# A change to a kernel

A Trainium2 kernel in raw Bass. Each change is traced through the code before it is run; then its result is given, and at the end why.

## The inputs

From the reference program:

~~~python
kernel_name = 'mk_sandwich_d1_jaxref_r4_0d2776'
~~~

The reference program's inputs, by name, type and shape:

~~~text
L0_attn_hidden_states: float32 [1, 2048, 1024]
L0_attn_Wq: float32 [1024, 1024]
L0_attn_Wk: float32 [1024, 1024]
L0_attn_Wv: float32 [1024, 1024]
L0_attn_Wo: float32 [1024, 1024]
L0_ffn_gate_codes: int32 [2752, 1024]
L0_ffn_gate_scales: float32 [2752, 16]
L0_ffn_up_codes: int32 [2752, 1024]
L0_ffn_up_scales: float32 [2752, 16]
L0_ffn_down_codes: int32 [1024, 2752]
L0_ffn_down_scales: float32 [1024, 43]
~~~

## The kernel

This version passes the check below. Parts that the changes do not touch are left out, as marked.

~~~python
from contextlib import ExitStack
import numpy as np
import concourse.bass as bass
from concourse import mybir
from concourse.alu_op_type import AluOpType as ALU
F32 = mybir.dt.float32
F16 = mybir.dt.float16
BF16 = mybir.dt.bfloat16
I32 = mybir.dt.int32
U32 = mybir.dt.uint32
ACT = mybir.ActivationFunctionType
AX_X = mybir.AxisListType.X
P = 128
S = 2048
E = 1024
HEADS = 16
D = E // HEADS
HALF = D // 2
I = 2752
BLOCK = 64
ST = S // P
# ... lines 22 to 27 stand in the diff
UNITS = KT * GW // CH
EPS = 1e-5
# ... lines 30 to 36 stand in the diff
       0.24611230194568634, 0.33791524171829224, 0.44070982933044434, 0.5626170039176941,
       0.7229568362236023, 1.0]
ZERO_CODE = 7
# ... lines 40 to 53 left out
class Signal:
    def __init__(self, sem, credit=0):
        self.sem, self.credit = sem, credit
    def done(self, item):
        return item + 1 + self.credit
    def room(self, item):
        return item + 1
class Loads:
    def __init__(self, sems, n=1):
        self.sems, self.n = sems, n
    def done(self, use):
        return (use + 1) * (16 * self.n)
class Step:
    def __init__(self, u, turn=None):
        self.u, self.turn = u, turn
    def has(self, k, n):
        return self.turn is not None or 0 <= self.u + k < n
    def item(self, k):
        return self.u + k if self.turn is None else self.turn * 2 + (self.u + k)
    def use(self, k):
        return (self.u + k) // 2 if self.turn is None else self.turn + (self.u + k) // 2
    def slot(self, k):
        return (self.u + k) % 2
def pipeline(eng, step, before, after, n):
    lo = after + after % 2
    hi = n - before - before % 2
    for s in range(-before, lo):
        step(Step(s))
    with eng.Fori(0, (hi - lo) // 2) as turn:
        for u in range(2):
            step(Step(lo + u, turn))
    for s in range(hi, n + after):
        step(Step(s))
class Count:
    def __init__(self, sem, base=0):
        self.sem, self.at = sem, base
    def one(self):
        self.at = self.at + 1
        return 1
def build(nc, x, wq, wk, wv, wo, cos, sin, codes, scales, scales_flat, out):
    ctx = ExitStack()
    with ctx:
        def sb(name, shape, dt, c=ctx):
            return c.enter_context(nc.sbuf_tensor(name, shape, dt))
        def ps(name, shape, dt, c):
            return c.enter_context(nc.psum_tensor(name, shape, dt))
        def sem(name):
            return ctx.enter_context(nc.semaphore(name))
        def signal(name, credit=0):
            return Signal(sem(name), credit)
# ... lines 104 to 118 stand in the diff
        wfac = sb("wfac", [P, 8], F32)
        coef = sb("coef", [P, 8], F32)
        minus_half = sb("minus_half", [P, 1], F32)
        eps = sb("eps", [P, 1], F32)
        c04 = ctx.enter_context(ExitStack())
        ident = sb("ident", [P, P], F32, c04)
# ... lines 125 to 131 stand in the diff
        def powers(v, chain, a, b):
            v.tensor_scalar(p2[:, a:b], allmax[:, a:b], 2.0 ** -60, 2.0 ** 60, ALU.max, ALU.min).then_inc(chain.sem, chain.one())
            v.wait_ge(chain.sem, chain.at)
            v.tensor_single_scalar(p2[:, a:b].bitcast(U32), p2[:, a:b].bitcast(U32), 0x7F800000,
                                              ALU.bitwise_and).then_inc(chain.sem, chain.one())
            v.wait_ge(chain.sem, chain.at)
            v.reciprocal(wfac[:, a:b], p2[:, a:b]).then_inc(chain.sem, chain.one())
            v.wait_ge(chain.sem, chain.at)
            v.tensor_scalar(wfac[:, a:b], wfac[:, a:b], W_SCALE, None, ALU.mult).then_inc(chain.sem, chain.one())
# ... lines 141 to 148 left out
        c0 = ctx.enter_context(ExitStack())
# ... lines 150 to 159 left out
        with nc.Block() as block:
            @block.sync
            def _(sp):
# ... lines 163 to 168 left out
            def _(pool):
# ... lines 170 to 174 left out
                pool.affine_select(out=ident[:, :], in_=ident[:, :], compare_op=ALU.not_equal, fill=1.0,
# ... lines 176 to 178 left out
                pool.wait_ge(s_max0.sem, s_max0.done(0))
                pool.partition_all_reduce(allmax[:, V_:D_ + 1], absmax[:, V_:D_ + 1], P,
                                          bass.bass_isa.ReduceOp.max).then_inc(s_all0.sem, 1)
# ... lines 182 to 188 stand in the diff
                v.wait_ge(d_flat.sems[0], d_flat.done(0))
                for m, c in enumerate((G_, U_, D_)):
                    v.tensor_reduce(col(absmax, c), flat[:, m, :], AX_X, ALU.max,
                                               apply_absolute_value=True).then_inc(chain.sem, chain.one())
                for k in range(KT):
                    v.wait_ge(d_wv.sems[k], d_wv.done(0))
                    v.tensor_reduce(col(vmax, k), wv_f32[:, k, :], AX_X, ALU.max,
                                               apply_absolute_value=True).then_inc(chain.sem, chain.one())
# ... lines 197 to 210 left out
            def _(a):
                a.wait_ge(s_fac0.sem, s_fac0.done(0))
                for k in range(KT):
                    a.activation(wv_pair[:, 0, k, :], wv_f32[:, k, :], ACT.Copy,
                                 scale=col(wfac, V_)).then_inc(s_wvhi.sem, 1)
# ... lines 216 to 232 left out
        tp = ps("tp1", [P, 2, KT, P], F32, c1)
        vp = ps("vp", [P, 2, 2, CH], F32, c1)
        d_x = loads("d_x", 2)
        d_ws = loads("d_ws", 2, 3)
        s_c1 = sem("s_c1")
        s_h = signal("s_h", 2)
        s_wm = signal("s_wm", 2)
        s_T1 = signal("s_T1", 2)
# ... lines 241 to 248 stand in the diff
        s_fac1 = signal("s_fac1")
        s_all1 = signal("s_all1")
        CHAIN1 = 4
        with nc.Block() as block:
# ... lines 253 to 256 left out
            def _(sp):
                def step(i, it, u):
                    sp.wait_ge(s_h.sem, s_h.room(i))
                    sp.dma_start(xt[:, u, :], x_tiles[bass.ds(i, 1)].rearrange("a p e -> p (a e)")
                                 ).then_inc(d_x.sems[u], 16)
                    sp.wait_ge(s_wm.sem, s_wm.room(i))
                    for m in range(3):
                        sp.dma_start(wst[:, u, m, :], w_parts[m][bass.ds(i, 1)].rearrange("a p e -> p (a e)")
                                     ).then_inc(d_ws.sems[u], 16)
                with sp.Fori(0, ST // 2) as it:
                    for u in range(2):
                        step(it * 2 + u, it, u)
            @block.tensor
            def _(pe):
                pe.sem_inc(s_T1.sem, s_T1.credit)
                def transposes(i, u):
                    pe.wait_ge(s_h.sem, s_h.done(i))
                    pe.wait_ge(s_tlo.sem, s_tlo.room(i))
                    for k in range(KT):
                        mm = pe.transpose(tp[:, u, k, :], ht[:, u, k * P:(k + 1) * P], ident[:, :])
# ... lines 277 to 283 stand in the diff
                                mm = pe.matmul(vp[:, u, n, :], hT[:, a, k, bass.ds(i * P, P)],
                                               wv_pair[:, b, k, n * CH:(n + 1) * CH],
                                               start=(k == 0 and a == b), stop=(k == KT - 1 and a == 1))
                    mm.then_inc(s_V.sem, 1)
                transposes(0, 0)
                with pe.Fori(0, ST // 2 - 1) as it:
                    for u in range(2):
                        transposes(it * 2 + u + 1, 1 - u)
                        project(it * 2 + u, u)
# ... lines 293 to 295 left out
            @block.scalar
            def _(a):
# ... lines 298 to 319 stand in the diff
                    v.wait_ge(d_x.sems[u], d_x.done(it))
                    layernorm_stats(v, chain, (xt[:, u, 0:CH], xt[:, u, CH:E]), st1[:, u, :], s_var1)
                    v.wait_ge(d_ws.sems[u], d_ws.done(it))
                    for m in range(3):
                        mx = v.tensor_reduce(wmax[:, m, bass.ds(i, 1)], wst[:, u, m, :], AX_X, ALU.max,
                                             apply_absolute_value=True)
                    mx.then_inc(s_wm.sem, 1)
                    v.wait_ge(s_root1.sem, s_root1.done(i))
                    v.tensor_scalar(st1[:, u, 14:15], st1[:, u, 14:15], H_SCALE, None, ALU.mult).then_inc(chain.sem, chain.one())
                    v.wait_ge(chain.sem, chain.at)
                    v.wait_ge(s_T1.sem, s_T1.room(i))
                    v.tensor_scalar(ht[:, u, :], xt[:, u, :], st1[:, u, 12:13], st1[:, u, 14:15],
                                    ALU.subtract, ALU.mult).then_inc(s_h.sem, 1)
                def lo(i, u):
# ... lines 334 to 346 stand in the diff
                with v.Fori(0, ST // 2 - 1) as it:
# ... lines 348 to 357 stand in the diff
                v.wait_ge(s_all1.sem, s_all1.done(0))
                powers(v, chain, Q_, O_ + 1)
# ... lines 360 to 363 left out
            def _(pool):
                with pool.Fori(0, ST // 2) as it:
# ... lines 366 to 395 left out
        with nc.Block() as block:
            @block.sync
            def _(sp):
# ... lines 399 to 428 left out
            def _(pe):
                pe.sem_inc(s_pq.sem, s_pq.credit)
                with pe.Fori(0, KT) as t:
                    for u in range(2):
                        j = t * 2 + u
                        pe.wait_ge(s_wtlo.sem, s_wtlo.done(j))
                        for c in range(SC):
                            pe.wait_ge(s_t1.sem, s_t1.room(j * SC + c))
                            for k in range(KT):
                                for a, b in ((0, 0), (0, 1), (1, 0)):
                                    mm = pe.matmul(pq[:, c, :], wt_pair[:, u, a, k, :],
# ... lines 440 to 443 left out
            def _(a):
                a.sem_inc(s_rhi.sem, s_rhi.credit)
                def weights(t, u):
                    a.wait_ge(d_wt.sems[u], d_wt.done(t))
                    a.wait_ge(s_pq.sem, s_pq.room((t * 2 + u) * SC + SC - 1))
                    a.activation(wt_pair[:, u, 0, :, :], wt[:, u, :, :], ACT.Copy,
                                 scale=col(wfac, (Q_, K_)[u])).then_inc(s_wthi.sem, 1)
# ... lines 451 to 456 left out
                def hi(t, u, c):
                    a.wait_ge(s_r.sem, s_r.done((t * 2 + u) * SC + c))
                    if c == 0:
                        a.wait_ge(d_qk.sems[u], d_qk.done(t))
                    a.activation(r_pair[:, u, 0, c * CH:(c + 1) * CH], rot[:, c % 2, 0, :], ACT.Copy,
                                 scale=QKV_DOWN).then_inc(s_rhi.sem, 1)
# ... lines 463 to 475 left out
            def _(v):
# ... lines 477 to 484 left out
                def tile(t, u, last):
                    for c in range(SC):
# ... lines 487 to 498 left out
                        v.tensor_tensor(rot[:, c % 2, 0, :], rot[:, c % 2, 0, :], rot[:, c % 2, 1, :],
                                        ALU.add).then_inc(s_r.sem, 1)
                        v.wait_ge(s_rhi.sem, s_rhi.done(n))
                        v.scalar_tensor_tensor(out=r_pair[:, u, 1, tok], in0=rot[:, c % 2, 0, :],
                                               scalar=QKV_DOWN, in1=r_pair[:, u, 0, tok], op0=ALU.mult,
                                               op1=ALU.subtract).then_inc(s_rlo.sem, 1)
                weights(0, 0)
                with v.Fori(0, KT - 1) as t:
                    tile(t, 0, False)
                    tile(t, 1, False)
# ... lines 509 to 711 stand in the diff
        tp5 = ps("tp5", [P, KT, P], F32, c4)
        d_wo = loads("d_wo", 2)
        d_xr = loads("d_xr", 2)
        d_x1 = loads("d_x1", 2)
# ... lines 716 to 722 stand in the diff
        s_mm = signal("s_mm", 2)
        s_rs = signal("s_rs")
# ... lines 725 to 737 left out
        CHAIN4 = 8
# ... lines 739 to 745 left out
        with nc.Block() as block:
            @block.sync
            def _(sp):
# ... lines 749 to 761 left out
                def step(st):
                    if st.has(-1, ST):
                        i, u = st.item(-1), st.slot(-1)
                        sp.wait_ge(s_x1.sem, s_x1.done(i))
                        sp.dma_start(x1_dram[bass.ds(i * P, P), :], xres[:, u, :]).then_inc(d_x1.sems[u], 16)
                    if st.has(1, ST):
                        load(st)
# ... lines 769 to 772 left out
            def _(pool):
                with pool.Fori(0, ST // 2) as it:
                    for u in range(2):
                        pool.wait_ge(s_var4.sem, s_var4.done(it * 2 + u))
                        inverse_root(pool, st4[:, u, 0:16], s_eps4, s_root4, it * 2 + u)
                        pool.wait_ge(s_var5.sem, s_var5.done(it * 2 + u))
                        inverse_root(pool, st4[:, u, 16:36], s_eps5, s_root5, it * 2 + u)
            @block.tensor
            def _(pe):
                for s in (s_t4, s_mm, s_t5):
                    pe.sem_inc(s.sem, s.credit)
                pe.wait_ge(s_wolo.sem, s_wolo.done(KT - 1))
# ... lines 785 to 794 stand in the diff
                        pe.wait_ge(s_ol4.sem, s_ol4.done(i))
                        pe.wait_ge(s_ap.sem, s_ap.room(i))
                        for n in range(2):
                            for k in range(KT):
                                for a, b in ((0, 0), (0, 1), (1, 0)):
                                    mm = pe.matmul(ap4[:, u, n, :], oT[:, u, a, k, :],
                                                   wo_pair[:, b, k, n * CH:(n + 1) * CH],
                                                   start=(k == 0 and a == b), stop=(k == KT - 1 and a == 1))
                        mm.then_inc(s_mm.sem, 1)
                    if st.has(-1, ST):
                        i, u = st.item(-1), st.slot(-1)
                        pe.wait_ge(s_xn.sem, s_xn.done(i))
                        pe.wait_ge(s_xlo.sem, s_xlo.room(i))
# ... lines 808 to 814 stand in the diff
                for k in range(KT):
                    a.wait_ge(d_wo.sems[k % 2], d_wo.done(k // 2))
                    a.activation(wo_pair[:, 0, k, :], xres[:, k % 2, :], ACT.Copy,
                                 scale=col(wfac, O_)).then_inc(s_wohi.sem, 1)
                def step(st):
                    if st.has(-2, ST):
                        i = st.item(-2)
                        a.wait_ge(s_t5.sem, s_t5.done(i))
                        a.activation(xnT[:, 0, :, bass.ds(i * P, P)], tp5[:, :, :], ACT.Copy
                                     ).then_inc(s_xhi.sem, 1)
                    if st.has(1, ST):
                        i, u = st.item(1), st.slot(1)
                        a.wait_ge(s_t4.sem, s_t4.done(i))
                        a.wait_ge(s_mm.sem, s_mm.room(i))
                        a.activation(oT[:, u, 0, :, :], tp4[:, :, :], ACT.Copy).then_inc(s_ohi.sem, 1)
                    if st.has(-1, ST):
                        i, u = st.item(-1), st.slot(-1)
                        a.wait_ge(s_rs.sem, s_rs.done(i))
                        a.wait_ge(s_x1.sem, s_x1.room(i))
                        a.activation(at[:, u, :], ap4[:, u, :, :].rearrange("p n c -> p (n c)"), ACT.Identity,
                                     bias=st4[:, u, 15:16], scale=st4[:, u, 14:15]).then_inc(s_ap.sem, 1)
                pipeline(a, step, 2, 2, ST)
            @block.vector
# ... lines 838 to 856 stand in the diff
                        v.wait_ge(s_xhi.sem, s_xhi.done(i))
                        v.tensor_tensor(xnT[:, 1, :, bass.ds(i * P, P)], tp5[:, :, :],
                                        xnT[:, 0, :, bass.ds(i * P, P)], ALU.subtract).then_inc(s_xlo.sem, 1)
                    if st.has(1, ST):
                        i, u = st.item(1), st.slot(1)
# ... lines 862 to 877 stand in the diff
                        v.wait_ge(s_raw4.sem, s_raw4.done(i))
                        scaled_variance(v, s1, 1, s_var4)
                        v.wait_ge(s_root4.sem, s_root4.done(i))
                        norm_scale(v, chain, s1, 1).then_inc(s_rs.sem, 1)
                        v.wait_ge(d_xr.sems[u], d_xr.done(st.use(-1)))
                        v.wait_ge(s_ap.sem, s_ap.done(i))
                        v.tensor_tensor(xres[:, u, :], xres[:, u, :], at[:, u, :], ALU.add).then_inc(s_x1.sem, 1)
# ... lines 885 to 976 left out
        with nc.Block() as block:
            @block.sync
            def _(sp):
# ... lines 980 to 1254 left out
                def output(i):
                    v.wait_ge(d_x1l.sems[i % 2], d_x1l.done(i // 2))
                    v.wait_ge(s_yn.sem, s_yn.done(i))
                    v.tensor_tensor(x1t[:, i % 2, :], x1t[:, i % 2, :], yn[:, i % 2, :], ALU.add
                                    ).then_inc(s_out.sem, 1)
# ... lines 1260 to 1265 left out
    order = [h * D + 2 * i + odd for t in range(KT) for odd in range(2) for h in (2 * t, 2 * t + 1)
             for i in range(HALF)]
# ... lines 1268 to 1304 left out
~~~

## The check

Each version is built for the chip and then run in the instruction-level simulator with its race detector on. The run must end, and the outputs must be finite and agree with the reference within bounds. A version can fail by a data race, a semaphore race, a deadlock, NaN or inf, wrong values, a read of memory that it has not written, or a refusal by the build. The simulator fills memory that was never written with NaN and refuses most reads of bytes that still belong to an earlier tile.

## Change 1, to the kernel above

~~~diff
--- before.py
+++ after.py
@@ -22,6 +22,7 @@
 KT = E // P
 CH = 512
 SC = S // CH
+DV = D + 1
 GW = 2 * P
 NG = -(-I // GW)
 IP = NG * GW
@@ -30,7 +31,7 @@
 H_SCALE = 2.0 ** 10
 W_SCALE = 2.0 ** 14
 QKV_DOWN = 2.0 ** -20
-P_SCALE = 2.0 ** 15
+GUARD = 57344.0
 MASKED = -(2.0 ** 100)
 NF4 = [-1.0, -0.6961928009986877, -0.5250730514526367, -0.39491748809814453, -0.28444138169288635,
        -0.18477343022823334, -0.09105003625154495, 0.0, 0.07958029955625534, 0.16093020141124725,
@@ -104,15 +105,16 @@
         def loads(name, slots=1, n=1):
             return Loads([sem(f"{name}{i}") for i in range(slots)], n)
         qk_dram = nc.dram_tensor("qk_pairs", (2, HEADS, 2, D, S), F16, kind="Internal").ap()
+        m_dram = nc.dram_tensor("row_max", (2, ST, P), F16, kind="Internal").ap()
         x1_dram = nc.dram_tensor("x1_rows", (S, E), F32, kind="Internal").ap()
         region1 = sb("region1", [P, 2 * KT * S], F16)
-        region2 = sb("region2", [P, 2 * KT * S], F16)
+        region2 = sb("region2", [P, 2 * ST * HEADS * DV], F16)
         hT = region1[:, :].rearrange("p (a k s) -> p a k s", a=2, k=KT)
         o_rows = region1[:, :].bitcast(F32).rearrange("p (t e) -> p t e", t=ST)
         y_rows = region1[:, :].bitcast(F32).rearrange("p (t e) -> p t e", t=ST)
         wv_f32 = region2[:, 0:2 * KT * E].bitcast(F32).rearrange("p (k n) -> p k n", k=KT)
-        v_rows = region2[:, :].rearrange("p (t h c) -> p t h c", t=ST, h=HEADS)
-        xnT = region2[:, :].rearrange("p (a k s) -> p a k s", a=2, k=KT)
+        v_rows = region2[:, :].bitcast(F32).rearrange("p (t h c) -> p t h c", t=ST, h=HEADS)
+        xnT = region2[:, 0:2 * KT * S].rearrange("p (a k s) -> p a k s", a=2, k=KT)
         absmax = sb("absmax", [P, 8], F32)
         allmax = sb("allmax", [P, 8], F32)
         p2 = sb("p2", [P, 8], F32)
@@ -125,7 +127,6 @@
         ident_bf = sb("ident_bf", [P, P], BF16, c04)
         mask_f32 = sb("mask_f32", [P, P], F32, c04)
         mask_bf = sb("mask_bf", [P, P], BF16, c04)
-        sums = sb("sums", [P, ST, HEADS, SC], F32, c04)
         Q_, K_, O_, V_, G_, U_, D_ = range(7)
         def col(t, n):
             return t[:, n:n + 1]
@@ -182,7 +183,6 @@
             @block.vector
             def _(v):
                 chain = Count(s_c0)
-                v.memset(sums[:, :, :, :], 0.0).then_inc(chain.sem, chain.one())
                 v.wait_ge(s_id.sem, s_id.done(5))
                 v.tensor_copy(ident_bf[:, :], ident[:, :]).then_inc(chain.sem, chain.one())
                 v.tensor_copy(mask_bf[:, :], mask_f32[:, :]).then_inc(chain.sem, chain.one())
@@ -241,8 +241,7 @@
         s_thi = signal("s_thi")
         s_tlo = signal("s_tlo", 2)
         s_V = signal("s_V")
-        s_vhi = signal("s_vhi")
-        s_vlo = signal("s_vlo", 2)
+        s_vout = signal("s_vout", 2)
         s_var1 = signal("s_var1")
         s_eps1 = signal("s_eps1")
         s_root1 = signal("s_root1")
@@ -277,7 +276,7 @@
                     mm.then_inc(s_T1.sem, 1)
                 def project(i, u):
                     pe.wait_ge(s_tlo.sem, s_tlo.done(i))
-                    pe.wait_ge(s_vlo.sem, s_vlo.room(i))
+                    pe.wait_ge(s_vout.sem, s_vout.room(i))
                     for n in range(2):
                         for k in range(KT):
                             for a, b in ((0, 0), (0, 1), (1, 0)):
@@ -298,22 +297,23 @@
                 def hi(i, u):
                     a.wait_ge(s_T1.sem, s_T1.done(i))
                     a.activation(hT[:, 0, :, bass.ds(i * P, P)], tp[:, u, :, :], ACT.Copy).then_inc(s_thi.sem, 1)
-                def v_hi(i, u):
+                a.sem_inc(s_vout.sem, s_vout.credit)
+                def v_out(i, u):
                     a.wait_ge(s_V.sem, s_V.done(i))
                     a.activation(v_rows[:, bass.ds(i, 1), :, 0:D].rearrange("p a h d -> p (a h) d"),
                                  vp[:, u, :, :].rearrange("p n (h d) -> p (n h) d", d=D), ACT.Copy,
-                                 scale=QKV_DOWN).then_inc(s_vhi.sem, 1)
+                                 scale=QKV_DOWN).then_inc(s_vout.sem, 1)
                 hi(0, 0)
                 with a.Fori(0, ST // 2 - 1) as it:
                     for u in range(2):
                         hi(it * 2 + u + 1, 1 - u)
-                        v_hi(it * 2 + u, u)
+                        v_out(it * 2 + u, u)
                 hi(ST - 1, 1)
-                v_hi(ST - 2, 0)
-                v_hi(ST - 1, 1)
+                v_out(ST - 2, 0)
+                v_out(ST - 1, 1)
             @block.vector
             def _(v):
-                for s in (s_h, s_wm, s_tlo, s_vlo):
+                for s in (s_h, s_wm, s_tlo):
                     v.sem_inc(s.sem, s.credit)
                 def rows(i, it, u):
                     chain = Count(s_c1, i * CHAIN1)
@@ -334,13 +334,6 @@
                     v.wait_ge(s_thi.sem, s_thi.done(i))
                     v.tensor_tensor(hT[:, 1, :, bass.ds(i * P, P)], tp[:, u, :, :],
                                     hT[:, 0, :, bass.ds(i * P, P)], ALU.subtract).then_inc(s_tlo.sem, 1)
-                def v_lo(i, u):
-                    v.wait_ge(s_vhi.sem, s_vhi.done(i))
-                    v.scalar_tensor_tensor(
-                        out=v_rows[:, bass.ds(i, 1), :, D:2 * D].rearrange("p a h d -> p (a h) d"),
-                        in0=vp[:, u, :, :].rearrange("p n (h d) -> p (n h) d", d=D), scalar=QKV_DOWN,
-                        in1=v_rows[:, bass.ds(i, 1), :, 0:D].rearrange("p a h d -> p (a h) d"),
-                        op0=ALU.mult, op1=ALU.subtract).then_inc(s_vlo.sem, 1)
                 rows(0, 0, 0)
                 rows(1, 0, 1)
                 lo(0, 0)
@@ -348,10 +341,7 @@
                     for u in range(2):
                         rows(it * 2 + u + 2, it + 1, u)
                         lo(it * 2 + u + 1, 1 - u)
-                        v_lo(it * 2 + u, u)
                 lo(ST - 1, 1)
-                v_lo(ST - 2, 0)
-                v_lo(ST - 1, 1)
                 chain = Count(s_c1, ST * CHAIN1)
                 v.wait_ge(s_wm.sem, s_wm.done(ST - 1))
                 v.tensor_reduce(absmax[:, 0:3], wmax[:, :, :], AX_X, ALU.max).then_inc(s_fac1.sem, 1)
@@ -509,203 +499,260 @@
                 tile(KT - 1, 0, False)
                 tile(KT - 1, 1, True)
         c2.close()
-        order = [15, 3, 11, 7, 14, 2, 10, 6, 13, 1, 9, 5, 12, 0, 8, 4]
-        tiles = [(u, qt) for u in range(2) for qt in order]
-        chunks = [-(-(qt + 1) // SC) for _, qt in tiles]
-        first = [sum(chunks[:m]) for m in range(len(tiles))]
-        NT, NCH = len(tiles), sum(chunks)
-        S_RING, P_RING, T_RING, PT_RING = 5, 8, 2, 4
-        assert NCH % S_RING == NCH % P_RING == NCH % T_RING == NCH % PT_RING == 0
-        def width(m, c):
-            return min(SC, tiles[m][1] + 1 - SC * c)
-        place = [(m, c) for m in range(NT) for c in range(chunks[m])]
-        LAG_EXP, LAG_T, LAG_PV = 4, 6, 8
+        CHUNK = 2 * P
+        GROUP = 4 * CHUNK
+        NQ = S // CHUNK
+        groups3 = []
+        for m in reversed(range(NQ)):
+            pieces = [(kt, m * CHUNK, CHUNK) for kt in range(2 * m + 1)] + [(2 * m + 1, m * CHUNK + P, P)]
+            for n in range(0, len(pieces), GROUP // CHUNK):
+                groups3.append((m, n == 0, n + GROUP // CHUNK >= len(pieces), pieces[n:n + GROUP // CHUNK]))
+        NGH = len(groups3)
+        PAIR = 2 * NGH
+        items = [(qt, c) for qt in reversed(range(ST)) for c in range(-(-(qt + 1) // SC))]
+        NI = len(items)
+        NX = NI + 1
+        assert NX * 2 % 2 == 0 and NQ % 2 == 0
+        per_slot = [[] for _ in range(NGH)]
+        for k in range(NI):
+            per_slot[k * (NGH - 1) // NI].append(k)
+        XLEAD, LAG_PV, P_RING = NGH + 7, 2, 4
+        assert PAIR % P_RING == 0
+        def n0(u, g):
+            return u * NGH + g
         def slots(eng, slot):
-            def look(t, z, last):
+            last_lag = XLEAD + LAG_PV
+            def look(t, y, last):
                 def at(lag):
-                    g0 = z - lag
-                    if g0 < 0 or (last and g0 >= NCH):
+                    g0 = y - lag
+                    if g0 < 0 or (last and g0 >= PAIR):
                         return None
-                    return (t, g0, t * NCH + g0) if g0 < NCH else (t + 1, g0 - NCH, t * NCH + g0)
+                    g0, more = g0 % PAIR, g0 // PAIR
+                    return t + more, g0 // NGH, g0 % NGH
                 return at
-            for z in range(LAG_PV):
-                slot(look(0, z, False))
+            for y in range(last_lag):
+                slot(look(0, y, False))
             with eng.Fori(0, HEADS // 2 - 1) as t:
-                for z in range(LAG_PV, LAG_PV + NCH):
-                    slot(look(t, z, False))
-            for z in range(LAG_PV, LAG_PV + NCH):
-                slot(look(HEADS // 2 - 1, z, True))
+                for y in range(last_lag, last_lag + PAIR):
+                    slot(look(t, y, False))
+            for y in range(last_lag, last_lag + PAIR):
+                slot(look(HEADS // 2 - 1, y, True))
         c3 = ctx.enter_context(ExitStack())
-        q_sb = sb("q_sb", [P, 2, S], F16, c3)
-        k_sb = sb("k_sb", [P, 2, 2, S], F16, c3)
-        probs = sb("probs", [P, P_RING, CH], F32, c3)
-        pt_pair = sb("pt_pair", [P, PT_RING, 2, CH], F16, c3)
-        mx = sb("mx", [P, NT, SC], F32, c3)
-        nbias = sb("nbias", [P, NT], F32, c3)
-        o_lo = sb("o_lo", [P, 2, D], F32, c3)
-        sp_ = ps("logits", [P, S_RING, CH], F32, c3)
-        tp3 = ps("tp3", [P, T_RING, CH], F32, c3)
-        op_bank = ps("op_bank", [P, CH], F32, c3)
-        op = op_bank[:, 0:2 * D]
-        d_q = loads("d_q", 2, 5)
-        s_QK = signal("s_QK", 2 * (NCH // 2))
-        s_mx = signal("s_mx")
-        s_cm = signal("s_cm")
-        s_nb = signal("s_nb")
-        s_P = signal("s_P", S_RING)
-        s_PT = signal("s_PT", P_RING)
-        s_pthi = signal("s_pthi")
-        s_ptlo = signal("s_ptlo", T_RING)
-        s_PV = signal("s_PV", PT_RING)
-        s_olo = signal("s_olo")
-        s_o = signal("s_o", 1)
+        xq = sb("xq", [P, 2, S], F16, c3)
+        xk = sb("xk", [P, 2, S], F16, c3)
+        q1 = sb("q1", [P, 2, S], F16, c3)
+        k1 = sb("k1", [P, 2, S], F16, c3)
+        q2 = sb("q2", [P, 2, S], F16, c3)
+        k2 = sb("k2", [P, 2, S], F16, c3)
+        probs = sb("probs", [P, P_RING, GROUP], F32, c3)
+        mx = sb("mx", [P, ST, SC], F32, c3)
+        nm = sb("nm", [P, 2, ST], F32, c3)
+        m16 = sb("m16", [ST, 2, P], F16, c3)
+        rinv = sb("rinv", [P, 2, 2], F32, c3)
+        st3 = ps("st3", [P, 2, GROUP], F32, c3)
+        sx = ps("sx", [P, 2, CH], F32, c3)
+        ob = ps("ob", [P, 2, CH], F32, c3)
+        d_X = loads("d_X", 2, 3)
+        d_M = loads("d_M", 2, 6)
+        d_ms = loads("d_ms", 2)
+        s_init = signal("s_init")
+        s_X = signal("s_X")
+        s_xr = signal("s_xr", 1)
+        s_nm = signal("s_nm")
+        s_T = signal("s_T")
+        s_m = signal("s_m", 1)
+        s_S = signal("s_S", 1)
+        s_P = signal("s_P", 2)
+        s_PV = signal("s_PV", P_RING)
+        s_rv = signal("s_rv")
+        s_o = signal("s_o", 2)
         with nc.Block() as block:
             @block.sync
             def _(sp):
-                with sp.Fori(0, HEADS // 2) as t:
+                def both(which, head):
+                    return qk_dram[which, bass.ds(head, 1)].rearrange("a b r s -> (a b r) s")
+                def part(which, head, n):
+                    return qk_dram[which, bass.ds(head, 1), n].rearrange("a r s -> (a r) s")
+                def load_max(head, u):
+                    sp.dma_start(xq[:, u, :], both(0, head)).then_inc(d_X.sems[u], 16)
+                    for copy in range(2):
+                        sp.dma_start(xk[copy * D:(copy + 1) * D, u, :], part(1, head, 0)).then_inc(d_X.sems[u], 16)
+                def load_main(head, u):
+                    sp.dma_start(q1[:, u, :], both(0, head)).then_inc(d_M.sems[u], 16)
+                    for copy in range(2):
+                        sp.dma_start(k1[copy * D:(copy + 1) * D, u, :], part(1, head, 0)).then_inc(d_M.sems[u], 16)
+                    sp.dma_start(q2[0:D, u, :], part(0, head, 0)).then_inc(d_M.sems[u], 16)
+                    sp.dma_start(k2[0:D, u, :], part(1, head, 1)).then_inc(d_M.sems[u], 16)
+                def spread_max(t, u):
+                    sp.wait_ge(s_m.sem, s_m.done(t * 2 + u))
+                    sp.dma_start(m_dram[u], m16[:, u, :]).then_inc(d_ms.sems[u], 16)
+                    sp.wait_ge(d_ms.sems[u], d_ms.done(t + 1))
+                    sp.dma_start(q2[D:P, u, :], m_dram[u:u + 1].rearrange("a t p -> a (t p)").to_broadcast([D, S])
+                                 ).then_inc(d_M.sems[u], 16)
+                for u in range(2):
+                    load_max(u, u)
+                load_main(0, 0)
+                with sp.Fori(0, HEADS // 2 - 1) as t:
                     for u in range(2):
                         head = t * 2 + u
-                        sp.wait_ge(s_QK.sem, s_QK.room((head + 1) * (NCH // 2) - 1))
-                        sem_u = d_q.sems[u]
-                        sp.dma_start(q_sb[:, u, :], qk_dram[0, bass.ds(head, 1)].rearrange("a b r s -> (a b r) s")
-                                     ).then_inc(sem_u, 16)
-                        for part in range(2):
-                            for copy in range(2):
-                                sp.dma_start(k_sb[copy * D:(copy + 1) * D, u, part, :],
-                                             qk_dram[1, bass.ds(head, 1), part].rearrange("a r s -> (a r) s")
-                                             ).then_inc(sem_u, 16)
+                        spread_max(t, u)
+                        sp.wait_ge(s_T.sem, s_T.done(head))
+                        load_max(head + 2, u)
+                        sp.wait_ge(s_S.sem, s_S.room(head * NGH))
+                        load_main(head + 1, 1 - u)
+                spread_max(HEADS // 2 - 1, 0)
+                sp.wait_ge(s_S.sem, s_S.room((HEADS - 2) * NGH))
+                load_main(HEADS - 1, 1)
+                spread_max(HEADS // 2 - 1, 1)
             @block.gpsimd
             def _(pool):
-                with pool.Fori(0, HEADS // 2) as t:
-                    for m in range(NT):
-                        pool.wait_ge(s_cm.sem, s_cm.done(t * NT + m))
-                        pool.tensor_tensor(nbias[:, m:m + 1], mx[:, m, 0:1], col(coef, 0),
-                                           ALU.mult).then_inc(s_nb.sem, 1)
+                for u in range(2):
+                    pool.memset(k2[D:P, u, :], GUARD).then_inc(s_init.sem, 1)
             @block.tensor
             def _(pe):
-                for s in (s_QK, s_PT, s_PV):
+                for s in (s_S, s_PV):
                     pe.sem_inc(s.sem, s.credit)
-                def logits(t, g0, g):
-                    m, c = place[g0]
-                    (u, qt), w = tiles[m], width(m, c)
-                    if m % (NT // 2) == 0 and c == 0:
-                        pe.wait_ge(d_q.sems[u], d_q.done(t))
-                    pe.wait_ge(s_P.sem, s_P.room(g))
-                    bank = sp_[:, g0 % S_RING, 0:w * P]
-                    diagonal = c == chunks[m] - 1
-                    for part in range(2):
-                        mm = pe.matmul(bank, q_sb[:, u, qt * P:(qt + 1) * P],
-                                       k_sb[:, u, part, c * CH:c * CH + w * P],
-                                       start=(part == 0), stop=(part == 1 and not diagonal))
+                def scores(t, u, g):
+                    m, _, _, pieces = groups3[g]
+                    n = (t * 2 + u) * NGH + g
+                    if g == 0:
+                        pe.wait_ge(d_M.sems[u], d_M.done(t))
+                    pe.wait_ge(s_P.sem, s_P.room(n))
+                    c0 = 0
+                    for kt, q0, w in pieces:
+                        bank = st3[:, n0(u, g) % 2, c0:c0 + w]
+                        diagonal = kt >= 2 * m
+                        keys = slice(kt * P, (kt + 1) * P)
+                        pe.matmul(bank, k1[:, u, keys], q1[:, u, q0:q0 + w], start=True, stop=False)
+                        mm = pe.matmul(bank, k2[:, u, keys], q2[:, u, q0:q0 + w], start=False, stop=not diagonal)
+                        if diagonal:
+                            mm = pe.matmul(st3[:, n0(u, g) % 2, c0:c0 + P], mask_bf[:, :], ident_bf[:, :],
+                                           start=False, stop=True)
+                        c0 += w
+                    mm.then_inc(s_S.sem, 1)
+                def item(t, u, k):
+                    head = t * 2 + u
+                    if k == 0:
+                        pe.wait_ge(d_X.sems[u], d_X.done(t))
+                    if k == 1:
+                        pe.wait_ge(s_m.sem, s_m.room(head))
+                    else:
+                        pe.wait_ge(s_xr.sem, s_xr.room(head * NI + max(k - 1, 0)))
+                    qt, c = items[k]
+                    w = min(CH, (qt + 1) * P - c * CH)
+                    b = (u * NX + k) % 2
+                    diagonal = (qt + 1) * P - c * CH <= CH
+                    mm = pe.matmul(sx[:, b, 0:w], xq[:, u, qt * P:(qt + 1) * P], xk[:, u, c * CH:c * CH + w],
+                                   start=True, stop=not diagonal)
                     if diagonal:
-                        mm = pe.matmul(sp_[:, g0 % S_RING, (w - 1) * P:w * P], ident_bf[:, :],
-                                       mask_bf[:, :], start=False, stop=True)
-                    mm.then_inc(s_QK.sem, 1)
-                def transposes(t, g0, g):
-                    w = width(*place[g0])
-                    pe.wait_ge(s_P.sem, s_P.done(g))
-                    pe.wait_ge(s_ptlo.sem, s_ptlo.room(g))
-                    for k in range(w):
-                        mm = pe.transpose(tp3[:, g0 % T_RING, k * P:(k + 1) * P],
-                                          probs[:, g0 % P_RING, k * P:(k + 1) * P], ident[:, :])
-                    mm.then_inc(s_PT.sem, 1)
-                def times_v(t, g0, g):
-                    m, c = place[g0]
-                    u, qt = tiles[m]
-                    pe.wait_ge(s_ptlo.sem, s_ptlo.done(g))
-                    if c == 0:
-                        pe.wait_ge(s_o.sem, s_o.room(t * NT + m))
-                    for k in range(width(m, c)):
-                        kt = c * SC + k
+                        mm = pe.matmul(sx[:, b, w - P:w], ident_bf[:, :], mask_bf[:, :], start=False, stop=True)
+                    mm.then_inc(s_X.sem, 1)
+                def turn_max(t, u):
+                    head = t * 2 + u
+                    pe.wait_ge(s_nm.sem, s_nm.done(head))
+                    pe.transpose(sx[0:ST, (u * NX + NI) % 2, 0:P], nm[:, u, :], ident[:, :]).then_inc(s_T.sem, 1)
+                def times_v(t, u, g):
+                    m, first, last, pieces = groups3[g]
+                    n = (t * 2 + u) * NGH + g
+                    pe.wait_ge(s_P.sem, s_P.done(n))
+                    if first:
+                        pe.wait_ge(s_o.sem, s_o.room((t * 2 + u) * NQ + (NQ - 1 - m)))
+                    c0 = 0
+                    for kt, q0, w in pieces:
                         v_at = v_rows[:, kt, bass.ds(t * 2 + u, 1), :].rearrange("p a c -> p (a c)")
-                        v_hi_at = v_rows[:, kt, bass.ds(t * 2 + u, 1), 0:D].rearrange("p a c -> p (a c)")
-                        at = slice(k * P, (k + 1) * P)
-                        pe.matmul(op[:, :], pt_pair[:, g0 % PT_RING, 0, at], v_at,
-                                  start=(kt == 0), stop=False)
-                        mm = pe.matmul(op[:, 0:D], pt_pair[:, g0 % PT_RING, 1, at], v_hi_at,
-                                       start=False, stop=(kt == qt))
+                        for j in range(w // P):
+                            tile = (q0 + j * P - m * CHUNK) // P
+                            mm = pe.matmul(ob[:, m % 2, tile * CHUNK:tile * CHUNK + DV],
+                                           probs[:, n0(u, g) % P_RING, c0:c0 + P], v_at,
+                                           start=(first and c0 == 0), stop=(kt == 2 * m + tile),
+                                           skip_group_check=True)
+                            c0 += P
                     mm.then_inc(s_PV.sem, 1)
                 def slot(at):
-                    for lag, stage in ((0, logits), (LAG_T, transposes), (LAG_PV, times_v)):
-                        if at(lag):
-                            stage(*at(lag))
+                    x, z, w = at(0), at(XLEAD), at(XLEAD + LAG_PV)
+                    if z:
+                        scores(*z)
+                    if x:
+                        t, u, q = x
+                        for k in per_slot[q]:
+                            item(t, u, k)
+                    if w:
+                        times_v(*w)
+                    if x and x[2] == NGH - 1:
+                        turn_max(x[0], x[1])
+                pe.wait_ge(s_init.sem, s_init.done(1))
                 slots(pe, slot)
             @block.scalar
             def _(a):
                 a.sem_inc(s_P.sem, s_P.credit)
-                def exponentials(t, g0, g):
-                    m, c = place[g0]
-                    (u, qt), w = tiles[m], width(m, c)
-                    if c == 0:
-                        a.wait_ge(s_nb.sem, s_nb.done(t * NT + m))
-                    a.wait_ge(s_PT.sem, s_PT.room(g))
-                    a.activation(probs[:, g0 % P_RING, 0:w * P], sp_[:, g0 % S_RING, 0:w * P],
-                                 ACT.Exp, bias=nbias[:, m:m + 1], scale=col(coef, 0),
-                                 accum_out=sums[:, qt, bass.ds(t * 2 + u, 1), c:c + 1]
-                                 .rearrange("p a c -> p (a c)")).then_inc(s_P.sem, 1)
-                def hi(t, g0, g):
-                    w = width(*place[g0])
-                    a.wait_ge(s_PT.sem, s_PT.done(g))
-                    a.wait_ge(s_PV.sem, s_PV.room(g))
-                    a.activation(pt_pair[:, g0 % PT_RING, 0, 0:w * P], tp3[:, g0 % T_RING, 0:w * P],
-                                 ACT.Copy, scale=P_SCALE).then_inc(s_pthi.sem, 1)
-                def p_v_lo(t, g0, g):
-                    m, c = place[g0]
-                    if c == chunks[m] - 1:
-                        a.wait_ge(s_PV.sem, s_PV.done(g))
-                        a.wait_ge(s_o.sem, s_o.room(t * NT + m))
-                        a.activation(o_lo[:, m % 2, :], op[:, D:2 * D], ACT.Copy).then_inc(s_olo.sem, 1)
+                a.sem_inc(s_m.sem, s_m.credit)
+                def exponentials(t, u, g):
+                    w = sum(piece[2] for piece in groups3[g][3])
+                    n = (t * 2 + u) * NGH + g
+                    a.wait_ge(s_S.sem, s_S.done(n))
+                    a.wait_ge(s_PV.sem, s_PV.room(n))
+                    a.activation(probs[:, n0(u, g) % P_RING, 0:w], st3[:, n0(u, g) % 2, 0:w], ACT.Exp,
+                                 scale=col(coef, 0)).then_inc(s_P.sem, 1)
+                def maxima(t, u):
+                    head = t * 2 + u
+                    a.wait_ge(s_T.sem, s_T.done(head))
+                    a.wait_ge(d_ms.sems[u], d_ms.done(t))
+                    a.activation(m16[:, u, :], sx[0:ST, (u * NX + NI) % 2, 0:P], ACT.Copy,
+                                 scale=1.0 / (D * GUARD)).then_inc(s_m.sem, 1)
                 def slot(at):
-                    for lag, stage in ((LAG_EXP, exponentials), (LAG_T, hi), (LAG_PV, p_v_lo)):
-                        if at(lag):
-                            stage(*at(lag))
+                    x, z = at(0), at(XLEAD)
+                    if z:
+                        exponentials(*z)
+                    if x and x[2] == NGH - 1:
+                        maxima(x[0], x[1])
+                for u in range(2):
+                    a.sem_inc(d_ms.sems[u], 16)
                 slots(a, slot)
             @block.vector
             def _(v):
-                for s in (s_ptlo, s_o):
+                for s in (s_xr, s_o):
                     v.sem_inc(s.sem, s.credit)
-                def maximum(t, g0, g):
-                    m, c = place[g0]
-                    v.wait_ge(s_QK.sem, s_QK.done(g))
-                    v.tensor_reduce(mx[:, m, c:c + 1], sp_[:, g0 % S_RING, 0:width(m, c) * P], AX_X, ALU.max,
-                                    negate=True).then_inc(s_mx.sem, 1)
-                def tile_maximum(t, g0, g):
-                    m, c = place[g0]
-                    if c == chunks[m] - 1:
-                        v.wait_ge(s_mx.sem, s_mx.done(g))
-                        if c:
-                            v.tensor_reduce(mx[:, m, 0:1], mx[:, m, 0:c + 1], AX_X,
-                                            ALU.min).then_inc(s_cm.sem, 1)
-                        else:
-                            v.sem_inc(s_cm.sem, 1)
-                def lo(t, g0, g):
-                    w = width(*place[g0])
-                    v.wait_ge(s_pthi.sem, s_pthi.done(g))
-                    v.scalar_tensor_tensor(out=pt_pair[:, g0 % PT_RING, 1, 0:w * P],
-                                           in0=tp3[:, g0 % T_RING, 0:w * P], scalar=P_SCALE,
-                                           in1=pt_pair[:, g0 % PT_RING, 0, 0:w * P], op0=ALU.mult,
-                                           op1=ALU.subtract).then_inc(s_ptlo.sem, 1)
-                def output(t, g0, g):
-                    m, c = place[g0]
-                    u, qt = tiles[m]
-                    if c == chunks[m] - 1:
-                        v.wait_ge(s_olo.sem, s_olo.done(t * NT + m))
-                        o_at = o_rows[:, qt, bass.ds((t * 2 + u) * D, D)]
-                        v.tensor_tensor(o_at, op[:, 0:D], o_lo[:, m % 2, :], ALU.add).then_inc(s_o.sem, 1)
+                v.memset(mx[:, :, :], 2.0 ** 120).then_inc(s_init.sem, 1)
+                v.wait_ge(s_init.sem, s_init.done(2))
+                def maximum(t, u, k):
+                    qt, c = items[k]
+                    w = min(CH, (qt + 1) * P - c * CH)
+                    v.wait_ge(s_X.sem, s_X.done((t * 2 + u) * NI + k))
+                    v.tensor_reduce(mx[:, qt, c:c + 1], sx[:, (u * NX + k) % 2, 0:w], AX_X, ALU.max,
+                                    negate=True).then_inc(s_xr.sem, 1)
+                def row_maxima(t, u):
+                    head = t * 2 + u
+                    v.wait_ge(s_xr.sem, s_xr.done(head * NI + NI - 1))
+                    v.tensor_reduce(nm[:, u, :], mx[:, :, :], AX_X, ALU.min).then_inc(s_nm.sem, 1)
+                def output(t, u, g):
+                    m, _, last, _ = groups3[g]
+                    if last:
+                        tile = (t * 2 + u) * NQ + (NQ - 1 - m)
+                        b = ob[:, m % 2, :].rearrange("p (j c) -> p j c", j=2)
+                        v.wait_ge(s_PV.sem, s_PV.done((t * 2 + u) * NGH + g))
+                        v.reciprocal(rinv[:, m % 2, :].unsqueeze(2), b[:, :, D:DV]).then_inc(s_rv.sem, 1)
+                        v.wait_ge(s_rv.sem, s_rv.done(tile))
+                        v.tensor_tensor(o_rows[:, 2 * m:2 * m + 2, bass.ds((t * 2 + u) * D, D)], b[:, :, 0:D],
+                                        rinv[:, m % 2, :].unsqueeze(2).to_broadcast([P, 2, D]),
+                                        ALU.mult).then_inc(s_o.sem, 1)
                 def slot(at):
-                    for lag, stage in ((0, maximum), (LAG_PV, output), (0, tile_maximum), (LAG_T, lo)):
-                        if at(lag):
-                            stage(*at(lag))
+                    x, w = at(0), at(XLEAD + LAG_PV)
+                    if x:
+                        t, u, q = x
+                        for k in per_slot[q]:
+                            maximum(t, u, k)
+                        if per_slot[q] and per_slot[q][-1] == NI - 1:
+                            row_maxima(t, u)
+                    if w:
+                        output(*w)
                 slots(v, slot)
         c3.close()
         c4 = ctx.enter_context(ExitStack())
         wo_pair = sb("wo_pair", [P, 2, KT, E], F16, c4)
         xres = sb("xres", [P, 2, E], F32, c4)
-        on = sb("on", [P, E], F32, c4)
         oT = sb("oT", [P, 2, 2, KT, P], F16, c4)
         at = sb("at", [P, 2, E], F32, c4)
         xn = sb("xn", [P, 2, E], F32, c4)
-        rinv = sb("rinv", [P, ST, HEADS], F32, c4)
         st4 = sb("st4", [P, 2, 36], F32, c4)
         tp4 = ps("tp4", [P, KT, P], F32, c4)
         ap4 = ps("ap4", [P, 2, 2, CH], F32, c4)
@@ -716,7 +763,6 @@
         s_c4 = sem("s_c4")
         s_wohi = signal("s_wohi")
         s_wolo = signal("s_wolo", 2)
-        s_on = signal("s_on")
         s_t4 = signal("s_t4", 1)
         s_ohi = signal("s_ohi")
         s_ol4 = signal("s_ol4", 1)
@@ -785,10 +831,9 @@
                 def step(st):
                     if st.has(1, ST):
                         i = st.item(1)
-                        pe.wait_ge(s_on.sem, s_on.done(i))
                         pe.wait_ge(s_ol4.sem, s_ol4.room(i))
                         for k in range(KT):
-                            mm = pe.transpose(tp4[:, k, :], on[:, k * P:(k + 1) * P], ident[:, :])
+                            mm = pe.transpose(tp4[:, k, :], o_rows[:, i, k * P:(k + 1) * P], ident[:, :])
                         mm.then_inc(s_t4.sem, 1)
                     if st.has(0, ST):
                         i, u = st.item(0), st.slot(0)
@@ -808,7 +853,8 @@
                         for k in range(KT):
                             mm = pe.transpose(tp5[:, k, :], xn[:, u, k * P:(k + 1) * P], ident[:, :])
                         mm.then_inc(s_t5.sem, 1)
-                pipeline(pe, step, 2, 2, ST)
+                for n in range(-2, ST + 2):
+                    step(Step(n))
             @block.scalar
             def _(a):
                 a.sem_inc(s_ap.sem, s_ap.credit)
@@ -838,19 +884,11 @@
             def _(v):
                 for s in (s_wolo, s_ol4, s_x1, s_xn, s_xlo):
                     v.sem_inc(s.sem, s.credit)
-                chain = Count(s_c4)
-                v.tensor_reduce(rinv[:, :, :], sums[:, :, :, :], AX_X, ALU.add).then_inc(chain.sem, chain.one())
-                v.wait_ge(chain.sem, chain.at)
-                v.reciprocal(rinv[:, :, :], rinv[:, :, :]).then_inc(chain.sem, chain.one())
-                v.wait_ge(chain.sem, chain.at)
-                v.tensor_scalar(rinv[:, :, :], rinv[:, :, :], 1.0 / P_SCALE, None, ALU.mult).then_inc(chain.sem, chain.one())
                 for k in range(KT):
                     v.wait_ge(s_wohi.sem, s_wohi.done(k))
                     v.scalar_tensor_tensor(out=wo_pair[:, 1, k, :], in0=xres[:, k % 2, :], scalar=col(wfac, O_),
                                            in1=wo_pair[:, 0, k, :], op0=ALU.mult,
                                            op1=ALU.subtract).then_inc(s_wolo.sem, 1)
-                v.wait_ge(chain.sem, chain.at)
-                start = chain.at
                 def step(st):
                     if st.has(-2, ST):
                         i = st.item(-2)
@@ -862,16 +900,9 @@
                         v.wait_ge(s_ohi.sem, s_ohi.done(i))
                         v.tensor_tensor(oT[:, u, 1, :, :], tp4[:, :, :], oT[:, u, 0, :, :],
                                         ALU.subtract).then_inc(s_ol4.sem, 1)
-                    if st.has(2, ST):
-                        i = st.item(2)
-                        v.wait_ge(s_t4.sem, s_t4.room(i))
-                        v.tensor_tensor(on[:, :].rearrange("p (h d) -> p h d", d=D),
-                                        o_rows[:, bass.ds(i, 1), :].rearrange("p a (h d) -> p (a h) d", d=D),
-                                        rinv[:, bass.ds(i, 1), :].rearrange("p a h -> p (a h)").unsqueeze(2)
-                                        .to_broadcast([P, HEADS, D]), ALU.mult).then_inc(s_on.sem, 1)
                     if st.has(-1, ST):
                         i, u = st.item(-1), st.slot(-1)
-                        chain = Count(s_c4, i * CHAIN4 + start)
+                        chain = Count(s_c4, i * CHAIN4)
                         s1, s2 = st4[:, u, 0:16], st4[:, u, 16:36]
                         v.wait_ge(s_mm.sem, s_mm.done(i))
                         layernorm_stats(v, chain, (ap4[:, u, 0, :], ap4[:, u, 1, :]), s1, s_raw4)
~~~

### Trace

1. Hunks in order.
 - Constants: `DV = D + 1` (65) is added, and `GUARD` replaces `P_SCALE`.
 - Buffers: `m_dram` is added. `region2` grows to 2*16*16*65 halves. `v_rows` becomes an F32 view [t, h, 65]. `xnT` is sliced to its old size.
 - `sums` and its memset go.
 - Phase 1: `s_vhi`/`s_vlo` become `s_vout` (credit 2). `v_out` on ScalarE replaces the hi/lo pair.
 - Phase 3 is rewritten: scores are held transposed, with a separate maxima pass (`sx`), broadcast through `m_dram` into `q2[D:P]`. New semaphores include `s_init`, `s_X`, `s_xr`, `s_nm`, `s_T`, `s_m`, `s_S`, `d_X`, `d_M`, `d_ms`.
 - Phase 4: `on`, `rinv` and `s_on` go. PE transposes `o_rows` directly in an unrolled loop. The chain base loses `start`.

2. Space. `region1` takes 65536 B and `region2` 66560 B per partition. The six F16 tiles of phase 3 take 6*8192 = 49152, and `probs` takes 4*1024*4 = 16384. That is 197632 plus about 3 KB of small tiles, below about 208 KiB. Phase 1 gains 1024 and loses 4096 of `sums`. PSUM in phase 3: `st3` four banks, `sx` two, `ob` two, eight in all. This fits.

3. Phase 1 handshake. ScalarE does `a.sem_inc(s_vout.sem, s_vout.credit)`, so the value starts at 2. PE waits `s_vout.room(i)` = i+1. For i = 2 it needs 3, which is the first `v_out`, the reader of `vp` slot 0. The increments come from one engine only. The removed `v_lo` had no other waiter. Closed by `scale=QKV_DOWN).then_inc(s_vout.sem, 1)`.

4. Who writes column 64 of `v_rows`? `v_out` writes `v_rows[:, bass.ds(i, 1), :, 0:D]`, that is columns 0..63. `times_v` reads all 65: `v_rows[:, kt, bass.ds(t * 2 + u, 1), :]` into `ob[..., tile * CHUNK:tile * CHUNK + DV]`. `output` takes `v.reciprocal(..., b[:, :, D:DV])` as the row sum, so the column has to hold 1.0. `DV` is new, and no added line writes `D:DV`. The older F16 layout with 128 columns had no such column. F32 element t*1040 + h*65 + 64 lies in the old `wv_f32` bytes only below 8192, so for t = 0..6 it is stale weight data. For t >= 8 it is past 8320, outside both `wv_f32` and the columns `v_out` writes: no printed write reaches it, and the simulator's fill is NaN. This is a real fault and is met at the first head: m = 7 reads kt 0..15, so `times_v` reads memory that nothing has written.

5. Is anything met before that? Counts first. Pieces per m are 2m+2: 16, 14, 12, 10, 8, 6, 4, 2, in fours: 4+4+3+3+2+2+1+1 = 20 = `NGH`. `PAIR` = 40, divisible by 4. `NI` = 4*(1+2+3+4) = 40 and `NX` = 41. `per_slot` uses k*19//40, at most 18, so slot 19 holds no item and only `turn_max`. `XLEAD` = 27, and `times_v` has lag 29.

6. Initialisation of phase 3. GpSimd: `pool.memset(k2[D:P, u, :], GUARD).then_inc(s_init.sem, 1)` for u = 0, 1: two increments. VectorE: `v.memset(mx[:, :, :], 2.0 ** 120).then_inc(s_init.sem, 1)`: a third. VectorE waits `s_init.done(2)` = 3, which needs all three. PE waits `s_init.done(1)` = 2. Which two? The pool and vector memsets are on different engines, with nothing ordering one against the other. The value 2 is reached by {pool 0, pool 1} or by {vector, pool 0}. The Trainium skill says the engines run in parallel and synchronise only through semaphores, so neither set is excluded. The wait was evidently meant for the two pool memsets, but the vector increment can stand in for the second.

7. Does the data still come out ordered? PE's first read of `k2` is `scores` at y = 27, after items that waited on `s_xr`. VectorE raises `s_xr` beyond its credit only after its own wait for 3, so both pool memsets precede that read. The item waits begin needing a real increment at k = 2 (room = head*40+1+1 = 2). The data is therefore safe, but the semaphore wait itself remains one that different increments can meet. PE executes it before `slots(pe, slot)`, ahead of every matmul of the phase.

8. Other multi-source semaphore: `d_ms`. ScalarE adds 16, the DMA adds 16 per turn. ScalarE's `d_ms.done(0)` = 16 is its own credit. The DMA comes only after `s_m.done(0)`, raised by ScalarE later in its queue. SP's `done(t + 1)` = 32 at t = 0 needs both. These are ordered, unlike `s_init`.

9. Overwrites by loads. `load_max(head + 2, u)` waits `s_T.done(head)`, which follows all items of that head. `load_main(head + 1, 1 - u)` waits `s_S.room(head * NGH)`: with credit 1 that is head*20 real increments, all scores of heads below `head`, so slot 1-u is free. The broadcast into `q2[D:P]` for a head follows the same wait made when that head's main was loaded.

10. Deadlock? Head 2's items at y = 40 need `load_max(2)`, which waits for `s_m` and `s_T` of head 0, raised around y = 19. Head 1's main load has `room(0)` = 1, met by the credit. Head 0's broadcast needs `s_m` of head 0, well before y = 27. No cycle.

11. Banks. Pieces of 256 columns share a bank of `st3`, but each accumulates fully before the next `start=True`. In `ob`, only the first matmul of a chunk has `start`. The second tile's columns then find cleared bits and overwrite, as the Trainium skill's page on PSUM describes. `ob` bank m % 2 is guarded by `s_o` with credit 2.

12. Phase 4. The pipeline on PE is unrolled for n = -2..17, so `o_rows[:, i, ...]` has integer i. The semaphore totals match the looped engines, since `item` gives the same numbers. `CHAIN4` starting at zero agrees with the removed three chain increments.

13. Weighing. Two faults stand: the unwritten ones column, and the PE wait at 2 on `s_init`, with three mutually unordered increments from two engines. The second is met at the head of phase 3, before any `times_v`, and holds by structure on every schedule. With the race detector on, a semaphore race is the forecast first failure, with a NaN or unwritten read behind it.

Verdict before the run: it fails with a semaphore race (chance of passing: 4 in 100).

### Result

The version failed with a semaphore race.

~~~text
SemaphoreRace: PE (I-1861) waits for semaphore $152 s_init >= 2, which can be met by Pool (I-1853) (incremented it to 1), Pool (I-1854) (incremented it to 2) and also by Pool (I-1853) (incremented it to 1), DVE (I-4528) (incremented it to 3): on hardware the wait may pass after either.
~~~

## Trying a fix

Step 6 found it: PE's wait for `s_init` >= 2 can be met by Pool (I-1853) and Pool (I-1854), or by Pool (I-1853) and DVE (I-4528). A repair makes both waits count every increment. Step 4's unwritten ones column needs its own counted memset.

~~~diff
--- before.py
+++ after.py
@@ -609,4 +609,5 @@
                 for u in range(2):
                     pool.memset(k2[D:P, u, :], GUARD).then_inc(s_init.sem, 1)
+                pool.memset(v_rows[:, :, :, D:DV], 1.0).then_inc(s_init.sem, 1)
             @block.tensor
             def _(pe):
@@ -681,5 +682,5 @@
                     if x and x[2] == NGH - 1:
                         turn_max(x[0], x[1])
-                pe.wait_ge(s_init.sem, s_init.done(1))
+                pe.wait_ge(s_init.sem, s_init.done(3))
                 slots(pe, slot)
             @block.scalar
@@ -714,5 +715,5 @@
                     v.sem_inc(s.sem, s.credit)
                 v.memset(mx[:, :, :], 2.0 ** 120).then_inc(s_init.sem, 1)
-                v.wait_ge(s_init.sem, s_init.done(2))
+                v.wait_ge(s_init.sem, s_init.done(3))
                 def maximum(t, u, k):
                     qt, c = items[k]
~~~

Four increments now exist, three from GpSimd and one from VectorE, and both waits ask for `s_init.done(3)` = 4, so no subset meets either. No waiter precedes its own increment, so no deadlock arises. The new memset fills column 64 of `v_rows` before `times_v`. Its strided pattern is a small build risk; a fault hidden in the long rewrite of phase 3 is the larger one. Chance of passing: 78 in 100.

The patched version failed with a data race.

~~~text
RaceCondition: Serialization hazard (Pool instruction with Q7 core 0 writing SBUF partitions 64-79 then Pool instruction with Q7 core 4 writing SBUF partitions 64-79): the earlier instruction is Pool instruction #57 and engine Pool is only synchronized with Pool instructions through #55 when the current instruction issues; two Q7 cores both reading, or both writing, the same 16 SBUF partitions at the same time can corrupt data and hang the Pool engine (seen on trn2 hardware). Make the Pool engine wait for the earlier instruction's completion before it issues the current one.
Earlier instruction:
I-1854 :  PL Memset out=[dt.float16@k2_set+264192:[[4096, 64], [1, 2048]]] mode=Const constant=31488  update:S[s_init]++1
Current instruction:
I-1855 :  PL Memset out=[dt.float32@region2_set+64:[[16640, 128], [65, 256]]] mode=Const constant=1065353216  update:S[s_init]++1
~~~

### A second try, on top of the first

The `s_init` race no longer shows. The first patch fell short: its own ones memset on GpSimd raised the new message. Q7 cores are counted from the operand's start partition. I-1854, Pool instruction #57, is the memset of `k2[D:P, u, :]` for u = 1 and starts at partition 64, so core 0 writes partitions 64-79. I-1855, the added memset of `v_rows`, starts at partition 0, so core 4 writes them. Pool was synchronized only through #55, with no wait between the two. A Pool wait for `s_init` >= 2 would let a VectorE increment stand in for a Pool one, the first fault again. Moving the ones memset to VectorE leaves Pool with two memsets of one core mapping and keeps the total at four increments.

~~~diff
--- before.py
+++ after.py
@@ -609,5 +609,4 @@
                 for u in range(2):
                     pool.memset(k2[D:P, u, :], GUARD).then_inc(s_init.sem, 1)
-                pool.memset(v_rows[:, :, :, D:DV], 1.0).then_inc(s_init.sem, 1)
             @block.tensor
             def _(pe):
@@ -714,4 +713,5 @@
                 for s in (s_xr, s_o):
                     v.sem_inc(s.sem, s.credit)
+                v.memset(v_rows[:, :, :, D:DV], 1.0).then_inc(s_init.sem, 1)
                 v.memset(mx[:, :, :], 2.0 ** 120).then_inc(s_init.sem, 1)
                 v.wait_ge(s_init.sem, s_init.done(3))
~~~

GpSimd keeps two memsets that both start at partition 64, so each core stays on its own partitions. VectorE adds two increments, and both waits still need all four. PE waits for them before any matmul, so the ones column is written before `times_v`. The two VectorE memsets touch different tiles. What may remain is a fault deeper in phase 3 that neither run reached. Chance of passing: 80 in 100.

The patched version passed the check.

The run confirms that a wait for all four increments of `s_init` clears the race and that the ones memset on VectorE clears the Q7 hazard; the version was not run on a chip. For the check it cures the fault. It orders slightly more than the data needs: PE's opening matmuls of phase 3 now wait for all four memsets. No run tested the ones memset alone, so step 4's unwritten read stays unshown.

## Why change 1 failed

The rule is the message's own: a wait that different sets of increments can meet is an error. Before the change there was no `s_init`, and the row sums came from `accum_out` into `sums`, so neither a shared wait nor a ones column was needed.

This race alone would not harm the result on a chip, by the code: PE's item k = 2 waits `s_xr` for 2, which VectorE raises past its credit only after its wait for all of `s_init`, and `scores` starts at slot 27.

The first try met a second rule, given by its message: two Q7 cores must not both read, or both write, the same 16 partitions at the same time. Both memsets of `k2` start at one partition, so they never broke it. The unwritten column 64, read by `times_v`, is a separate fault that would harm (not run).

On a chip. Only the checker objects to this; by the code and the pages no harm to the result on a chip follows (not run).

The trace in hindsight. The forecast of a semaphore race was right, and step 6 decided it. A phrase of step 13 is false: it calls the three increments mutually unordered, but the two from Pool come in queue order; only VectorE's is unordered against them. Step 7's argument that the data stays ordered holds on recount: `room(1)` is 2 against a credit of 1. Step 4's unwritten read was not reached by any run; it rests on no printed line writing column 64, with left-out lines unseen. The patched version writes that column, so its pass agrees with step 4 without showing the unwritten read. Step 2's "about 3 KB" of small tiles is an estimate. The patched version keeps the code of steps 2, 3 and 8 to 12, so those doubts closed rightly under the simulator.

To carry over. When a change adds initialising writes on two engines under one semaphore, list every increment and ask of each wait below the total whether another subset of increments could meet it. When a layout gains a column, find the write that fills it.
